# A change to a kernel

A Trainium2 kernel in raw Bass. Each change is traced through the code before it is run; then its result is given, and at the end why.

## The inputs

From the reference program:

~~~python
kernel_name = 'mk_conv_preact_d1_conv_nchw256_54c41c'
_drawn_inputs = setup_inputs
def setup_inputs(seed: int = 0):
    np.random.seed(seed)
    _w = jnp.asarray
    def _rec_inputs():
        import jax
        import jax.numpy as jnp
        _gk = jax.random.key(seed)
        x = -0.0003957 + 1 * jax.random.normal(jax.random.fold_in(_gk, 1), (64, 256, 28, 28), jnp.float32)
        return x
    x = _rec_inputs()
    def _L0_conv_setup():
        import jax, jax.numpy as jnp
        import numpy as np
        from jax import lax
        K = 8
        SCALE = 100.0
        @jax.custom_vjp
        def bin_w(x):
            return jnp.sign(x)
        def _bin_w_fwd(x):
            return (jnp.sign(x), None)
        def _bin_w_bwd(_, g):
            return (g,)
        bin_w.defvjp(_bin_w_fwd, _bin_w_bwd)
        @jax.custom_vjp
        def bin_a(x):
            return jnp.sign(x)
        def _bin_a_fwd(x):
            return (jnp.sign(x), x)
        def _bin_a_bwd(x, g):
            return (g * jnp.clip(2.0 - jnp.abs(2.0 * x), 0.0, None),)
        bin_a.defvjp(_bin_a_fwd, _bin_a_bwd)
        @jax.custom_vjp
        def sdp(m, z, rv):
            return (rv @ z)[0] + m
        def _sdp_fwd(m, z, rv):
            return ((rv @ z)[0] + m, rv)
        def _sdp_bwd(rv, g):
            grad_m = g
            grad_z = rv.T @ g[None, :] * np.sqrt(SCALE)
            return (grad_m, grad_z, jnp.zeros_like(rv))
        sdp.defvjp(_sdp_fwd, _sdp_bwd)
        def _forward(x, M, Z, alpha, rv):
            N = M.size
            m = M.reshape(N)
            z = Z.reshape(K, N)
            A = m * m + jnp.sum(z * z, axis=0) / SCALE
            inv = lax.rsqrt(A)
            m_used = m + lax.stop_gradient(m * inv - m)
            z_used = z + lax.stop_gradient(z * inv - z)
            w = sdp(m_used, z_used, rv)
            bw = bin_w(w).reshape(M.shape)
            ba = bin_a(x)
            out = lax.conv_general_dilated(ba, bw, window_strides=(1, 1), padding=((1, 1), (1, 1)), dimension_numbers=('NCHW', 'OIHW', 'NCHW'))
            return out * alpha
        key = jax.random.key(seed)
        k1, k2, k3, k4, k5 = jax.random.split(key, 5)
        x = jax.random.normal(k1, (64, 256, 28, 28), dtype=jnp.float32)
        M = jax.random.normal(k2, (256, 256, 3, 3), dtype=jnp.float32)
        Z = jax.random.normal(k3, (8, 256, 256, 3, 3), dtype=jnp.float32)
        alpha = jax.random.uniform(k4, (256, 1, 1), dtype=jnp.float32)
        rv = jax.random.normal(k5, (1, 8), dtype=jnp.float32) * np.float32(1.0 / np.sqrt(SCALE))
        return {'x': x, 'M': M, 'Z': Z, 'alpha': alpha, 'rv': rv}
    _L0_conv_all = _L0_conv_setup()
    _L0_conv_in = {k: v for k, v in _L0_conv_all.items() if k in ('M', 'Z', 'alpha', 'rv', )}
    del _L0_conv_all
    return {
        "x": x,
        "L0_conv_M": _L0_conv_in["M"],
        "L0_conv_Z": _L0_conv_in["Z"],
        "L0_conv_alpha": _L0_conv_in["alpha"],
        "L0_conv_rv": _L0_conv_in["rv"],
    }
def setup_inputs(seed=0):
    import zlib
    import numpy as np
    out = dict(_drawn_inputs(seed))
    spreads = {}
    factors = {}
    for name, (base, spread) in spreads.items():
        noise = np.random.default_rng([zlib.crc32(name.encode()), seed]).standard_normal(out[name].shape)
        drawn = base * np.exp(spread * noise) if base else spread * noise
        out[name] = jnp.asarray(drawn.astype(out[name].dtype))
    for name, factor in factors.items():
        out[name] = (out[name] * factor).astype(out[name].dtype)
    return out
~~~

## The kernel

This version passes the check below. Parts that the changes do not touch are left out, as marked.

~~~python
from contextlib import ExitStack
import concourse.bass as bass
from concourse import mybir
P = 128
ALU = mybir.AluOpType
ACT = mybir.ActivationFunctionType
BF16 = mybir.dt.bfloat16
F32 = mybir.dt.float32
F32R = mybir.dt.float32r
I32 = mybir.dt.int32
I16 = mybir.dt.int16
U16 = mybir.dt.uint16
GROUPS = 32
GN_EPS = 1e-5
# ... lines 15 to 28 stand in the diff
def conv_preact(nc, x, M, Z, alpha, rv, out):
    N, C, H, W = x.shape
# ... lines 31 to 41 stand in the diff
    CW = CB * TAPS
    UNITS = HALVES * CI // CB
    LOADS = UNITS // 2
    PARTS = P // CB
    GROUP_UNITS = UNITS // HALVES
    CPG = C // GROUPS
    INV_LAG = 2
    SIGN_LAG = 3
    BUILD_AT = GROUP_UNITS + SIGN_LAG
    TAP_ROUNDS = 3
    QUAD = 32
    KQ = P // QUAD
# ... lines 54 to 60 stand in the diff
    m_v = M.rearrange("o i a b -> o (i a b)")
    alpha_v = alpha.rearrange("(h p) a b -> h p (a b)", p=P)
    with ExitStack() as ctx:
        def sb(name, shape, dt):
            return ctx.enter_context(nc.sbuf_tensor(name, shape, dt))
        def psum(name, shape, dt):
# ... lines 67 to 85 stand in the diff
        one = sb("one", [P, P], F32)
        hundredth = sb("hundredth", [P, QUAD], F32)
        select = sb("select", [P, KQ, QUAD], F32)
# ... lines 89 to 108 stand in the diff
        stored = [sem(f"stored{i}") for i in range(SLOTS)]
        const_step = sem("const_step")
        borders_zero = sem("borders_zero")
        mix_step = sem("mix_step")
        z_squares_done = sem("z_squares_done")
        m_squares_done = sem("m_squares_done")
        q_done = sem("q_done")
# ... lines 116 to 122 left out
        act_sums_done = sem("act_sums_done")
        dve_sums_done = sem("dve_sums_done")
        bn_step = sem("bn_step")
        grp_done = sem("grp_done")
        grp_copied = sem("grp_copied")
        var_step = sem("var_step")
        var_done = sem("var_done")
        rstd_done = sem("rstd_done")
        shift_done = sem("shift_done")
        signs_done = sem("signs_done")
        first_done = sem("first_done")
        rest_done = sem("rest_done")
        part_done = sem("part_done")
        whole_done = sem("whole_done")
        low_done = sem("low_done")
        out_done = sem("out_done")
        def need(eng, s, value):
# ... lines 140 to 149 stand in the diff
            sp.dma_start(rv_sb[:], rv.to_broadcast([P, K])).then_inc(consts_loaded, 16)
            for h in range(HALVES):
                sp.dma_start(alpha_sb[:, h:h + 1], alpha_v[h]).then_inc(consts_loaded, 16)
            def load_weights(c):
                b, h = divmod(c, HALVES)
                need(sp, q_done, 2 * (c - ZR + 1))
                need(sp, z_squares_done, 2 * (c - ZR + 1))
                need(sp, m_squares_done, 2 * (c - ZR + 1))
                cols = slice(b * 2 * CW, (b + 1) * 2 * CW)
                for kq in range(K // KQ):
                    for j in range(KQ):
# ... lines 161 to 188 stand in the diff
                pe.wait_ge(z_loaded[c // 2 % ZR], Z_DMAS * (c // 2 // ZR + 1))
                need(pe, w_done, c - 2)
                cols = slice(c % 2 * CW, (c % 2 + 1) * CW)
                for kq in range(K // KQ):
                    for j in range(KQ):
                        pe.matmul(q_ps[c % 3][j * QUAD:(j + 1) * QUAD, 0:CW], mix[:, kq],
                                  z_sb[:, c // 2 % ZR, kq, j, cols], start=kq == 0, stop=False)
                for j in range(KQ):
                    mm = pe.matmul(q_ps[c % 3][j * QUAD:(j + 1) * QUAD, 0:CW], one[:, j * QUAD:(j + 1) * QUAD],
                                   m_sb[:, c // 2 % ZR, cols], start=False, stop=True)
                mm.then_inc(q_done, 1)
            def unit_a(c):
                pe.wait_ge(z_squares_done, c + 1)
                need(pe, inv_done, c - 1)
                for kq in range(K // KQ):
                    for j in range(KQ):
                        pe.matmul(a_ps[c % 2][j * QUAD:(j + 1) * QUAD, 0:CW], hundredth[:],
                                  z_sq[:, c % SQ, kq * KQ + j], start=kq == 0, stop=False)
                pe.wait_ge(m_squares_done, c + 1)
                for j in range(KQ):
                    mm = pe.matmul(a_ps[c % 2][j * QUAD:(j + 1) * QUAD, 0:CW], one[:, j * QUAD:(j + 1) * QUAD],
                                   m_sq[:, c % SQ], start=False, stop=True)
                mm.then_inc(a_done, 1)
            def pack_taps(ch):
                pe.wait_ge(w_sign_done, GROUP_UNITS * (ch + 1))
                v = [w_sign[:, ch, h].rearrange("p (i t) -> p t i", t=TAPS) for h in range(HALVES)]
                for g in range(TAP_ROUNDS):
                    n = ch * TAP_ROUNDS + g
                    if n >= 2:
                        pe.wait_ge(act_wts_done, n // 2)
                        need(pe, dve_wts_done, (n - 1) // 2)
                    for t in range(TAPS // TAP_ROUNDS):
                        tap = g * (TAPS // TAP_ROUNDS) + t
                        o = taps_ps[n % 2][:, t * P:(t + 1) * P]
                        pe.matmul(o, v[0][:, tap, :], ident[:, 0], start=t == 0, stop=False, skip_group_check=True)
# ... lines 224 to 251 stand in the diff
                unit_q(c)
                if c >= 1:
                    unit_a(c - 1)
# ... lines 255 to 276 stand in the diff
                act.wait_ge(z_loaded[c // 2 % ZR], Z_DMAS * (c // 2 // ZR + 1))
                need(act, a_done, c - SQ + 1)
                z = z_sb[:, c // 2 % ZR].rearrange("p q j f -> p (q j) f")[:, :, c % 2 * CW:(c % 2 + 1) * CW]
                nc.scalar.activation(z_sq[:, c % SQ], z, ACT.Square).then_inc(z_squares_done, 1)
            def unit_inv(c):
                act.wait_ge(a_done, c + 1)
                need(act, w_done, c - QR + 1)
                nc.scalar.activation(inv[:, c % QR], a_ps[c % 2][:, 0:CW],
                                     ACT.Abs_reciprocal_sqrt).then_inc(inv_done, 1)
            def unit_sign(c):
                act.wait_ge(w_done, c + 1)
                b, h = divmod(c // 2, HALVES)
                ch, slot = divmod(b * 2 + c % 2, PARTS)
                nc.scalar.activation(w_sign[:, ch, h, slot * CW:(slot + 1) * CW], w[:, c % QR],
                                     ACT.Sign).then_inc(w_sign_done, 1)
            def copy_taps(n):
                ch, g = divmod(n, TAP_ROUNDS)
                act.wait_ge(taps_done, n + 1)
# ... lines 295 to 329 stand in the diff
                    unit_inv(c - INV_LAG)
                if c >= SIGN_LAG:
                    unit_sign(c - SIGN_LAG)
# ... lines 333 to 369 stand in the diff
            def after(ins):
                made[0] += 1
                ins.then_inc(const_step, 1)
                pool.wait_ge(const_step, made[0])
            after(nc.gpsimd.memset(select[:], 0.0))
            for k in range(KQ):
                after(nc.gpsimd.affine_select(out=select[:, k], in_=select[:, k], compare_op=ALU.not_equal, fill=1.0,
                                              base=-k, pattern=[[-KQ, QUAD]], channel_multiplier=1))
# ... lines 378 to 381 left out
            after(nc.gpsimd.affine_select(out=hundredth[:], in_=hundredth[:], compare_op=ALU.is_ge, fill=0.0, base=0,
                                          pattern=[[-KQ, QUAD]], channel_multiplier=1))
            after(nc.gpsimd.affine_select(out=hundredth[:], in_=hundredth[:], compare_op=ALU.is_ge, fill=0.0,
                                          base=KQ - 1, pattern=[[KQ, QUAD]], channel_multiplier=-1))
            for k, value in enumerate((1.0, PACK + 1.0, -1.0)):
                after(nc.gpsimd.memset(ident[:, k], 0.0))
                after(nc.gpsimd.affine_select(out=ident[:, k], in_=ident[:, k], compare_op=ALU.not_equal, fill=value,
                                              base=0, pattern=[[-1, P]], channel_multiplier=1))
            v = average[:].rearrange("p (g c) -> p g c", c=CPG)
            after(nc.gpsimd.memset(average[:], 1.0 / CPG))
            after(nc.gpsimd.affine_select(out=v, in_=v, compare_op=ALU.is_ge, fill=0.0, base=0,
                                          pattern=[[-CPG, P // CPG], [0, CPG]], channel_multiplier=1))
# ... lines 394 to 413 stand in the diff
            dve.wait_ge(consts_loaded, 16 * (1 + HALVES))
            dve.wait_ge(const_step, 1 + KQ)
            for kq in range(K // KQ):
                nc.vector.tensor_scalar(mix[:, kq], select[:, 0], rv_sb[:, kq * KQ:kq * KQ + 1], None,
                                        ALU.mult).then_inc(mix_step, 1)
            for k in range(1, KQ):
                for kq in range(K // KQ):
                    dve.wait_ge(mix_step, (k - 1) * (K // KQ) + kq + 1)
                    nc.vector.scalar_tensor_tensor(out=mix[:, kq], in0=select[:, k],
                                                   scalar=rv_sb[:, kq * KQ + k:kq * KQ + k + 1], in1=mix[:, kq],
                                                   op0=ALU.mult, op1=ALU.add).then_inc(mix_step, 1)
            def unit_m_squares(c):
                dve.wait_ge(z_loaded[c // 2 % ZR], Z_DMAS * (c // 2 // ZR + 1))
                need(dve, a_done, c - SQ + 1)
                m = m_sb[:, c // 2 % ZR, c % 2 * CW:(c % 2 + 1) * CW]
                nc.vector.tensor_tensor(m_sq[:, c % SQ], m, m, ALU.mult).then_inc(m_squares_done, 1)
            def unit_w(c):
                dve.wait_ge(inv_done, c + 1)
                dve.wait_ge(q_done, c + 1)
                need(dve, w_sign_done, c - QR + 1)
                nc.vector.tensor_tensor(w[:, c % QR], q_ps[c % 3][:, 0:CW], inv[:, c % QR],
                                        ALU.mult).then_inc(w_done, 1)
            def copy_taps(n):
                ch, g = divmod(n, TAP_ROUNDS)
                dve.wait_ge(taps_done, n + 1)
# ... lines 439 to 498 stand in the diff
                    unit_w(c - INV_LAG)
# ... lines 500 to 545 stand in the diff
    import concourse.bacc as _bacc
    from concourse import mybir as _mybir
    from concourse.bass_utils import run_bass_kernel_spmd as _run
    nc = _bacc.Bacc("TRN2", target_bir_lowering=False, num_devices=1)
    arrays, args = {}, []
    for name in _INS:
# ... lines 552 to 558 left out
~~~

## The check

Each version is built for the chip and then run in the instruction-level simulator with its race detector on. The run must end, and the outputs must be finite and agree with the reference within bounds. A version can fail by a data race, a semaphore race, a deadlock, NaN or inf, wrong values, a read of memory that it has not written, or a refusal by the build. The simulator fills memory that was never written with NaN and refuses most reads of bytes that still belong to an earlier tile.

## Change 1, to the kernel above

~~~diff
--- before.py
+++ after.py
@@ -15,14 +15,12 @@
 Z_SCALE = 100.0
 PACK = 4095
 FRACTION = 65536.0
-SLOTS = 9
-LOAD_LEAD = 7
-STAT_LEAD = 3
-GROUP_LEAD = 2
-SIGN_LEAD = 1
-OUT_LAG = 2
-RING = 3
+TRI = 3
+BODY = 4
+TOP = 16
 SPLIT = 14
+STAT_LEAD = 2
+OWN_SLOTS = 4
 ZR = 3
 SQ = 2
 QR = 4
@@ -31,11 +29,17 @@
     K, CO, CI, KH, KW = Z.shape
     HALVES = C // P
     assert H == W and HALVES == 2 and CO == C and CI == C and KH == 3 and KW == 3
-    assert SLOTS % RING == 0 and N % SLOTS == 1 and N > 3 * SLOTS
+    TRIPLES = N // TRI
+    BODIES = TRIPLES // BODY
+    assert N % TRI == 1 and TRIPLES % BODY == 1 and BODIES > 3 and BODY % 2 == 0
     assert SPLIT * P < PACK / 2 and 9 * C - SPLIT * P < PACK / 2 and 9 * C * (PACK + 1) < 2 ** 24
     PIX = H * W
-    TR = H // 2
-    HALF_PIX = TR * W
+    HALF_PIX = PIX // 2
+    SIDE = (H - TOP) // 2
+    TILES = TRI + 2
+    TOP_PIX = TOP * W
+    SIDE_PIX = SIDE * W
+    SLOTS = TRI * BODY
     PH, PW = H + 2, W + 2
     TAPS = KH * KW
     CB = 32
@@ -54,7 +58,9 @@
     CONST_STEPS = 2 * 4 + 3 + 3 + 1 + KQ
     Z_DMAS = 16 * (K // KQ * KQ + 1)
     PRODUCTS = HALVES * TAPS
-    BODIES = N // SLOTS
+    EARLY = TRI * STAT_LEAD
+    Z_FLOATS = ZR * K * 2 * CW
+    X_FLOATS = max(SLOTS * HALVES * PIX, OWN_SLOTS * HALVES * PIX + Z_FLOATS)
     x_v = x.rearrange("n (h p) a b -> n p h (a b)", p=P)
     out_v = out.rearrange("n (h p) a b -> n p h (a b)", p=P)
     z_v = Z.rearrange("(q k) (h j o) i a b -> q h o k j (i a b)", k=KQ, j=KQ, o=QUAD)
@@ -67,19 +73,14 @@
             return ctx.enter_context(nc.psum_tensor(name, shape, dt))
         def sem(name):
             return ctx.enter_context(nc.semaphore(name))
-        x_sb = sb("x_sb", [P, SLOTS, HALVES, PIX], F32)
-        signs = sb("signs", [P, RING, HALVES, PH * PW], F32R)
+        x_flat = sb("x_sb", [P, X_FLOATS], F32)
+        signs = sb("signs", [P, 2 * TRI, HALVES, PH * PW], F32R)
         wts = sb("wts", [P, HALVES, TAPS, P], F32R)
-        z_sb = sb("z_sb", [P, ZR, K // KQ, KQ, 2 * CW], F32)
         m_sb = sb("m_sb", [P, ZR, 2 * CW], F32)
-        z_sq = sb("z_sq", [P, SQ, K, CW], F32)
         m_sq = sb("m_sq", [P, SQ, CW], F32)
-        inv = sb("inv", [P, QR, CW], F32)
-        w = sb("w", [P, QR, CW], F32)
-        w_sign = sb("w_sign", [P, HALVES, HALVES, PARTS * CW], BF16)
-        part = sb("part", [P, RING, PIX], I32)
-        whole = sb("whole", [P, PIX], I32)
-        low = sb("low", [P, PIX], F32)
+        part = sb("part", [P, TILES, 512], I32)
+        whole = sb("whole", [P, 2, TRI, PIX], I32)
+        low = sb("low", [P, 2, TRI, PIX], F32)
         rv_sb = sb("rv_sb", [P, K], F32)
         alpha_sb = sb("alpha_sb", [P, HALVES], F32)
         ident = sb("ident", [P, 3, P], BF16)
@@ -89,20 +90,30 @@
         mix = sb("mix", [P, K // KQ, QUAD], F32)
         average = sb("average", [P, P], F32)
         unread = sb("unread", [P, 2, PIX], BF16)
-        bn = sb("bn", [P, RING, 2, 6], F32)
-        chan = sb("chan", [P, RING, 4], F32)
-        grp = sb("grp", [P, RING, 4], F32)
-        mean_sq = sb("mean_sq", [P, RING, 2], F32)
-        var = sb("var", [P, RING, 2], F32)
-        var_eps = sb("var_eps", [P, RING, 2], F32)
-        rstd = sb("rstd", [P, RING, 2], F32)
-        shift = sb("shift", [P, RING, 2], F32)
-        conv_ps = [psum(f"conv_ps{i}", [P, 2, 512], F32) for i in range(RING)]
+        bn = sb("bn", [P, TRI, 4, 6], F32)
+        chan = sb("chan", [P, BODY, TRI, 4], F32)
+        grp = sb("grp", [P, BODY, TRI, 4], F32)
+        mean_sq = sb("mean_sq", [P, BODY, TRI, 2], F32)
+        var = sb("var", [P, BODY, TRI, 2], F32)
+        var_eps = sb("var_eps", [P, BODY, TRI, 2], F32)
+        rstd = sb("rstd", [P, BODY, TRI, 2], F32)
+        shift = sb("shift", [P, BODY, TRI, 2], F32)
+        x_sb = x_flat[:, 0:SLOTS * HALVES * PIX].rearrange("p (s h f) -> p s h f", h=HALVES, f=PIX)
+        z_sb = x_flat[:, OWN_SLOTS * HALVES * PIX:OWN_SLOTS * HALVES * PIX + Z_FLOATS].rearrange(
+            "p (r q j f) -> p r q j f", r=ZR, q=K // KQ, j=KQ)
+        z_sq = whole[:].bitcast(F32).rearrange("p r t f -> p (r t f)")[:, 0:SQ * K * CW].rearrange(
+            "p (r k f) -> p r k f", r=SQ, k=K)
+        low_flat = low[:].rearrange("p r t f -> p (r t f)")
+        inv = low_flat[:, 0:QR * CW].rearrange("p (r f) -> p r f", r=QR)
+        w = low_flat[:, QR * CW:2 * QR * CW].rearrange("p (r f) -> p r f", r=QR)
+        w_sign = low_flat[:, 2 * QR * CW:2 * QR * CW + HALVES * PARTS * CW].bitcast(BF16).rearrange(
+            "p (c h f) -> p c h f", c=HALVES, h=HALVES)
+        conv_ps = [psum(f"conv_ps{i}", [P, 512], F32) for i in range(TILES)]
         grp_ps = psum("grp_ps", [P, 512], F32)
-        wt_ps = psum("wt_ps", [P, 512], F32)
-        q_ps = [conv_ps[0][:, 0], conv_ps[0][:, 1], conv_ps[1][:, 0]]
-        a_ps = [conv_ps[1][:, 1], conv_ps[2][:, 0]]
-        taps_ps = [wt_ps[:], conv_ps[2][:, 1]]
+        wt_ps = [psum(f"wt_ps{i}", [P, 512], F32) for i in range(2)]
+        q_ps = conv_ps[0:3]
+        a_ps = conv_ps[3:5]
+        taps_ps = wt_ps
         consts_loaded = sem("consts_loaded")
         z_loaded = [sem(f"z_loaded{i}") for i in range(ZR)]
         x_loaded = [sem(f"x_loaded{i}") for i in range(SLOTS)]
@@ -140,10 +151,28 @@
             if not (isinstance(value, int) and value <= 0):
                 eng.wait_ge(s, value)
         def bodies(eng, body):
-            body(0, SLOTS, True, False)
+            body(0, BODY, True, False)
             with eng.Fori(1, BODIES - 1, 1) as r:
-                body(r, SLOTS, False, False)
-            body(BODIES - 1, SLOTS + N % SLOTS, False, True)
+                body(r, BODY, False, False)
+            body(BODIES - 1, BODY + 1, False, True)
+        def width(t, last):
+            return 1 if last and t == BODY + 1 else 0 if last and t > BODY + 1 else TRI
+        def slot_of(t, j):
+            return (TRI * t + j) % SLOTS
+        def laps(t, j):
+            return (TRI * t + j) // SLOTS
+        def columns(b):
+            return TOP_PIX if b < TRI else TRI * SIDE_PIX if b < TILES else 2 * SIDE_PIX
+        def bank(b):
+            return b if b < TILES else 1
+        def flat_tile(v, b):
+            return v if b < TRI or b == TILES else v.rearrange("p (j f) -> p j f", j=TRI)
+        def image_tile(v, b):
+            if b < TRI:
+                return v[:, b, 0:TOP_PIX]
+            if b == TILES:
+                return v[:, 0, TOP_PIX:PIX]
+            return v[:, :, TOP_PIX + (b - TRI) * SIDE_PIX:TOP_PIX + (b - TRI + 1) * SIDE_PIX]
         block = ctx.enter_context(nc.Block())
         @block.sync
         def _(sp):
@@ -161,28 +190,35 @@
                         sp.dma_start(z_sb[:, c % ZR, kq, j],
                                      z_v[kq, h, :, :, j, cols]).then_inc(z_loaded[c % ZR], 16)
                 sp.dma_start(m_sb[:, c % ZR], m_v[h * P:(h + 1) * P, cols]).then_inc(z_loaded[c % ZR], 16)
-            def load(r, s, first):
-                lap, slot = divmod(s, SLOTS)
-                if not (first and lap == 0):
-                    sp.wait_ge(stored[slot], (r + lap) * 16)
-                sp.dma_start(x_sb[:, slot], x_v[r * SLOTS + s]).then_inc(x_loaded[slot], 16)
-            def store(r, s):
-                sp.wait_ge(out_done, (r * SLOTS + s + 1) * HALVES)
-                sp.dma_start(out_v[r * SLOTS + s], x_sb[:, s % SLOTS]).then_inc(stored[s % SLOTS], 16)
+            def load(r, t, j, first):
+                if not (first and laps(t, j) == 0):
+                    sp.wait_ge(stored[slot_of(t, j)], (r + laps(t, j)) * 16)
+                sp.dma_start(x_sb[:, slot_of(t, j)], x_v[r * SLOTS + TRI * t + j]).then_inc(x_loaded[slot_of(t, j)], 16)
+            def store(r, t, j):
+                sp.wait_ge(out_done, (r * SLOTS + TRI * t + j + 1) * HALVES)
+                sp.dma_start(out_v[r * SLOTS + TRI * t + j], x_sb[:, slot_of(t, j)]).then_inc(stored[slot_of(t, j)], 16)
             for c in range(LOADS):
                 load_weights(c)
                 if c == LOADS - 4:
-                    load(0, 0, True)
-            for s in range(1, LOAD_LEAD):
-                load(0, s, True)
+                    load(0, 0, 0, True)
+            for i in range(1, SLOTS):
+                if i == OWN_SLOTS:
+                    sp.wait_ge(q_done, UNITS)
+                    sp.wait_ge(z_squares_done, UNITS)
+                load(0, i // TRI, i % TRI, True)
             def body(r, count, first, last):
-                for s in range(count):
-                    store(r, s)
-                    if s + LOAD_LEAD < count or not last:
-                        load(r, s + LOAD_LEAD, first)
+                for t in range(count):
+                    store(r, t, 0)
+                    store(r, t, 1)
+                    if width(t + BODY, last) > 0:
+                        load(r, t + BODY, 0, first)
+                    store(r, t, 2)
+                    for j in range(1, width(t + BODY, last)):
+                        load(r, t + BODY, j, first)
             bodies(sp, body)
-            for s in range(SLOTS):
-                sp.wait_ge(stored[s], 16 * (BODIES + (1 if s < N % SLOTS else 0)))
+            store(BODIES - 1, BODY + 1, 0)
+            for n in range(SLOTS):
+                sp.wait_ge(stored[n], 16 * len(range(n, N, SLOTS)))
         @block.tensor
         def _(pe):
             def unit_q(c):
@@ -224,28 +260,35 @@
                         pe.matmul(o, v[1][:, tap, :], ident[:, 1], start=False, stop=False, skip_group_check=True)
                         mm = pe.matmul(o, v[1][:, tap, :], ident[:, 2], start=False, stop=True, skip_group_check=True)
                     mm.then_inc(taps_done, 1)
-            def group(i, s):
-                pe.wait_ge(act_sums_done, 2 * (i + 1))
-                pe.wait_ge(dve_sums_done, i + 1)
-                need(pe, grp_copied, i)
-                pe.matmul(grp_ps[:, 0:4], average[:], chan[:, s % RING], start=True, stop=True).then_inc(grp_done, 1)
-            def products(s, n0, n1):
+            def group(g, t, j0, j1, images):
+                need(pe, act_sums_done, (images - EARLY) * 2)
+                pe.wait_ge(dve_sums_done, images)
+                need(pe, grp_copied, g)
+                pe.matmul(grp_ps[:, 0:4 * (j1 - j0)], average[:],
+                          chan[:, t % BODY, j0:j1].rearrange("p j k -> p (j k)"), start=True,
+                          stop=True).then_inc(grp_done, 1)
+            def products(t, b, n0, n1):
                 for n in range(n0, n1):
                     ch, tap = divmod(n, TAPS)
                     kh, kw = divmod(tap, KW)
-                    v = signs[:, s % RING, ch].rearrange("p (a b) -> p a b", b=PW)
-                    for t in range(2):
-                        mm = pe.matmul(conv_ps[s % RING][:, t, 0:HALF_PIX], wts[:, ch, tap],
-                                       v[:, t * TR + kh:(t + 1) * TR + kh, kw:kw + W], start=n == 0,
-                                       stop=n == PRODUCTS - 1, skip_group_check=True)
+                    v = signs[:, t % 2 * TRI:(t % 2 + 1) * TRI, ch].rearrange("p j (a b) -> p j a b", b=PW)
+                    if b < TRI:
+                        e = v[:, b, kh:kh + TOP, kw:kw + W]
+                    elif b == TILES:
+                        e = v[:, 0, TOP + kh:H + kh, kw:kw + W]
+                    else:
+                        row = TOP + (b - TRI) * SIDE + kh
+                        e = v[:, :, row:row + SIDE, kw:kw + W]
+                    mm = pe.matmul(conv_ps[bank(b)][:, 0:columns(b)], wts[:, ch, tap], e, start=n == 0,
+                                   stop=n == PRODUCTS - 1, skip_group_check=True)
                 return mm
-            def first_products(i, s):
-                pe.wait_ge(signs_done, (i + 1) * HALVES)
-                need(pe, low_done, i - RING + 1)
-                products(s, 0, SPLIT).then_inc(first_done, 1)
-            def rest_products(i, s):
-                pe.wait_ge(part_done, i + 1)
-                products(s, SPLIT, PRODUCTS).then_inc(rest_done, 1)
+            def first_products(k, t, b, signed, number):
+                pe.wait_ge(signs_done, (k * TRI + signed) * HALVES)
+                need(pe, low_done, number - TILES + 1)
+                products(t, b, 0, SPLIT).then_inc(first_done, 1)
+            def rest_products(t, b, number):
+                pe.wait_ge(part_done, number + 1)
+                products(t, b, SPLIT, PRODUCTS).then_inc(rest_done, 1)
             pe.wait_ge(const_step, CONST_STEPS)
             pe.wait_ge(mix_step, K)
             for c in range(UNITS):
@@ -255,22 +298,29 @@
                 if c == BUILD_AT:
                     pack_taps(0)
                 if c == UNITS - 4:
-                    group(0, 0)
+                    group(0, 0, 0, 1, 1)
             unit_a(UNITS - 1)
             pack_taps(1)
-            group(1, 1)
+            group(1, 0, 1, TRI, TRI)
             pe.wait_ge(act_wts_done, HALVES * TAP_ROUNDS // 2)
             pe.wait_ge(dve_wts_done, HALVES * TAP_ROUNDS // 2)
             def body(r, count, first, last):
-                for s in range(count):
-                    i = r * SLOTS + s
-                    first_products(i, s)
-                    if s + GROUP_LEAD < count or not last:
-                        group(i + GROUP_LEAD, s + GROUP_LEAD)
-                    if not (first and s == 0):
-                        rest_products(i - 1, s - 1)
+                for t in range(count):
+                    k = r * BODY + t
+                    for b in range(TILES):
+                        number = k * TILES + b
+                        first_products(k, t, b, min(b + 1, TRI), number)
+                        if b == (3 if first and t == 0 else 0) and width(t + 1, last) > 0:
+                            group(k + 2, t + 1, 0, width(t + 1, last), k * TRI + TRI + width(t + 1, last))
+                        if not (first and t == 0 and b == 0):
+                            rest_products(t if b > 0 else t - 1, b - 1 if b > 0 else TILES - 1, number - 1)
             bodies(pe, body)
-            rest_products(N - 1, SLOTS + N % SLOTS - 1)
+            number = TRIPLES * TILES
+            first_products(TRIPLES, BODY + 1, 0, 1, number)
+            rest_products(BODY, TILES - 1, number - 1)
+            first_products(TRIPLES, BODY + 1, TILES, 1, number + 1)
+            rest_products(BODY + 1, 0, number)
+            rest_products(BODY + 1, TILES, number + 1)
         @block.scalar
         def _(act):
             def unit_squares(c):
@@ -295,35 +345,35 @@
                 nt = TAPS // TAP_ROUNDS
                 nc.scalar.activation(wts[:, ch, g * nt:(g + 1) * nt].rearrange("p t o -> p (t o)"),
                                      taps_ps[n % 2][:, 0:nt * P], ACT.Copy).then_inc(act_wts_done, 1)
-            def sums(r, s):
-                lap, slot = divmod(s, SLOTS)
-                act.wait_ge(x_loaded[slot], (r + lap + 1) * 16)
-                need(act, act_sums_done, (r * SLOTS + s) * 2)
-                nc.scalar.activation(unread[:, 0], x_sb[:, slot, 0], ACT.Copy, scale=1.0 / PIX,
-                                     accum_out=chan[:, s % RING, 0:1]).then_inc(act_sums_done, 1)
-                nc.scalar.activation(unread[:, 1], x_sb[:, slot, 0], ACT.Square, scale=1.0 / W,
-                                     accum_out=chan[:, s % RING, 1:2]).then_inc(act_sums_done, 1)
-            def copy_group(i, s):
-                act.wait_ge(grp_done, i + 1)
-                nc.scalar.activation(grp[:, s % RING], grp_ps[:, 0:4], ACT.Copy).then_inc(grp_copied, 1)
-            def deviation(i, s):
-                act.wait_ge(var_done, i + 1)
-                nc.scalar.activation(rstd[:, s % RING], var_eps[:, s % RING],
+            def sums(r, t, j):
+                act.wait_ge(x_loaded[slot_of(t, j)], (r + laps(t, j) + 1) * 16)
+                need(act, act_sums_done, (r * SLOTS + TRI * t + j - EARLY) * 2)
+                x0 = x_sb[:, slot_of(t, j), 0]
+                nc.scalar.activation(unread[:, 0], x0, ACT.Copy, scale=1.0 / PIX,
+                                     accum_out=chan[:, t % BODY, j, 0:1]).then_inc(act_sums_done, 1)
+                nc.scalar.activation(unread[:, 1], x0, ACT.Square, scale=1.0 / W,
+                                     accum_out=chan[:, t % BODY, j, 1:2]).then_inc(act_sums_done, 1)
+            def copy_group(g, t, j0, j1):
+                act.wait_ge(grp_done, g + 1)
+                nc.scalar.activation(grp[:, t % BODY, j0:j1].rearrange("p j k -> p (j k)"),
+                                     grp_ps[:, 0:4 * (j1 - j0)], ACT.Copy).then_inc(grp_copied, 1)
+            def deviation(g, t, j0, j1):
+                act.wait_ge(var_done, g + 1)
+                nc.scalar.activation(rstd[:, t % BODY, j0:j1], var_eps[:, t % BODY, j0:j1],
                                      ACT.Abs_reciprocal_sqrt).then_inc(rstd_done, 1)
-            def image_signs(i, s):
-                act.wait_ge(shift_done, i + 1)
-                need(act, rest_done, i - RING + 1)
+            def image_signs(k, g, t, j):
+                act.wait_ge(shift_done, g + 1)
+                need(act, rest_done, (k - 1) * TILES)
                 for h in range(HALVES):
-                    o = signs[:, s % RING, h].rearrange("p (a b) -> p a b", b=PW)[:, 1:H + 1, 1:W + 1]
-                    nc.scalar.activation(o, x_sb[:, s % SLOTS, h].rearrange("p (a b) -> p a b", b=W), ACT.Sign,
-                                         bias=shift[:, s % RING, h:h + 1],
-                                         scale=rstd[:, s % RING, h:h + 1]).then_inc(signs_done, 1)
-            def fraction(i, s):
-                act.wait_ge(first_done, i + 1)
-                need(act, whole_done, i - RING + 1)
-                nc.scalar.activation(part[:, s % RING].rearrange("p (t f) -> p t f", t=2),
-                                     conv_ps[s % RING][:, :, 0:HALF_PIX], ACT.Copy, scale=-FRACTION / PACK,
-                                     bias=FRACTION / 2).then_inc(part_done, 1)
+                    o = signs[:, t % 2 * TRI + j, h].rearrange("p (a b) -> p a b", b=PW)[:, 1:H + 1, 1:W + 1]
+                    nc.scalar.activation(o, x_sb[:, slot_of(t, j), h].rearrange("p (a b) -> p a b", b=W), ACT.Sign,
+                                         bias=shift[:, t % BODY, j, h:h + 1],
+                                         scale=rstd[:, t % BODY, j, h:h + 1]).then_inc(signs_done, 1)
+            def fraction(b, number):
+                act.wait_ge(first_done, number + 1)
+                need(act, whole_done, number - TILES + 1)
+                nc.scalar.activation(part[:, bank(b), 0:columns(b)], conv_ps[bank(b)][:, 0:columns(b)], ACT.Copy,
+                                     scale=-FRACTION / PACK, bias=FRACTION / 2).then_inc(part_done, 1)
             for c in range(UNITS):
                 unit_squares(c)
                 if c >= INV_LAG:
@@ -333,37 +383,48 @@
                 if c == BUILD_AT:
                     copy_taps(0)
                     copy_taps(2)
-                if c == UNITS - 5:
-                    sums(0, 0)
                 if c == UNITS - 3:
-                    copy_group(0, 0)
+                    copy_group(0, 0, 0, 1)
                 if c == UNITS - 2:
-                    deviation(0, 0)
+                    deviation(0, 0, 0, 1)
                     act.wait_ge(borders_zero, 1)
-                    image_signs(0, 0)
+                    image_signs(0, 0, 0, 0)
             unit_inv(UNITS - 2)
             unit_sign(UNITS - 3)
             unit_inv(UNITS - 1)
             unit_sign(UNITS - 2)
             unit_sign(UNITS - 1)
-            sums(0, 1)
             copy_taps(4)
-            copy_group(1, 1)
-            deviation(1, 1)
-            sums(0, 2)
+            copy_group(1, 0, 1, TRI)
+            deviation(1, 0, 1, TRI)
+            image_signs(0, 1, 0, 1)
             def body(r, count, first, last):
-                for s in range(count):
-                    i = r * SLOTS + s
-                    if s + SIGN_LEAD < count or not last:
-                        image_signs(i + SIGN_LEAD, s + SIGN_LEAD)
-                    if s + GROUP_LEAD < count or not last:
-                        copy_group(i + GROUP_LEAD, s + GROUP_LEAD)
-                    if s + STAT_LEAD < count or not last:
-                        sums(r, s + STAT_LEAD)
-                    if s + GROUP_LEAD < count or not last:
-                        deviation(i + GROUP_LEAD, s + GROUP_LEAD)
-                    fraction(i, s)
+                for t in range(count):
+                    k = r * BODY + t
+                    start = first and t == 0
+                    later, then = width(t + STAT_LEAD, last), width(t + 1, last)
+                    for b in range(TILES):
+                        if start and b == 0:
+                            fraction(0, 0)
+                            image_signs(0, 1, 0, 2)
+                            continue
+                        if b < later:
+                            sums(r, t + STAT_LEAD, b)
+                        fraction(b, k * TILES + b)
+                        if b == (3 if start else 0):
+                            copy_group(k + 2, t + 1, 0, then)
+                        if b == (4 if start else 1):
+                            deviation(k + 2, t + 1, 0, then)
+                        if start and b == 2:
+                            sums(r, t + STAT_LEAD, 0)
+                        if not start and 2 <= b < 2 + then:
+                            image_signs(k + 1, k + 2, t + 1, b - 2)
+                    if start:
+                        for j in range(TRI):
+                            image_signs(k + 1, k + 2, t + 1, j)
             bodies(act, body)
+            fraction(0, TRIPLES * TILES)
+            fraction(TILES, TRIPLES * TILES + 1)
         @block.gpsimd
         def _(pool):
             made = [0]
@@ -394,20 +455,20 @@
             after(nc.gpsimd.affine_select(out=v, in_=v, compare_op=ALU.is_ge, fill=0.0, base=CPG - 1,
                                           pattern=[[CPG, P // CPG], [0, CPG]], channel_multiplier=-1))
             nc.gpsimd.memset(signs[:].bitcast(F32), 0.0).then_inc(borders_zero, 1)
-            def variance(i, s):
-                pool.wait_ge(grp_copied, i + 1)
-                k = s % RING
-                n = i * 2
-                mean = grp[:, k, 0:4:2]
-                nc.gpsimd.tensor_tensor(mean_sq[:, k], mean, mean, ALU.mult).then_inc(var_step, 1)
-                pool.wait_ge(var_step, n + 1)
-                nc.gpsimd.tensor_tensor(var[:, k], grp[:, k, 1:4:2], mean_sq[:, k], ALU.subtract).then_inc(var_step, 1)
-            for s in range(GROUP_LEAD):
-                variance(s, s)
+            def variance(g, t, j0, j1):
+                pool.wait_ge(grp_copied, g + 1)
+                v = slice(j0, j1)
+                mean = grp[:, t % BODY, v, 0:4:2]
+                nc.gpsimd.tensor_tensor(mean_sq[:, t % BODY, v], mean, mean, ALU.mult).then_inc(var_step, 1)
+                pool.wait_ge(var_step, g * 2 + 1)
+                nc.gpsimd.tensor_tensor(var[:, t % BODY, v], grp[:, t % BODY, v, 1:4:2], mean_sq[:, t % BODY, v],
+                                        ALU.subtract).then_inc(var_step, 1)
+            variance(0, 0, 0, 1)
+            variance(1, 0, 1, TRI)
             def body(r, count, first, last):
-                for s in range(count):
-                    if s + GROUP_LEAD < count or not last:
-                        variance(r * SLOTS + s + GROUP_LEAD, s + GROUP_LEAD)
+                for t in range(count):
+                    if width(t + 1, last) > 0:
+                        variance(r * BODY + t + 2, t + 1, 0, width(t + 1, last))
             bodies(pool, body)
         @block.vector
         def _(dve):
@@ -439,60 +500,73 @@
                 nt = TAPS // TAP_ROUNDS
                 nc.vector.tensor_copy(wts[:, ch, g * nt:(g + 1) * nt].rearrange("p t o -> p (t o)"),
                                       taps_ps[n % 2][:, 0:nt * P]).then_inc(dve_wts_done, 1)
-            def sums(r, s, first_output=None, second_output=None, third_output=None):
-                lap, slot = divmod(s, SLOTS)
-                dve.wait_ge(x_loaded[slot], (r + lap + 1) * 16)
-                k = s % RING
-                n = (r * SLOTS + s) * 3
-                nc.vector.bn_stats(bn[:, k, 0], x_sb[:, slot, 1, 0:HALF_PIX]).then_inc(bn_step, 1)
-                if first_output:
-                    first_output()
-                nc.vector.bn_stats(bn[:, k, 1], x_sb[:, slot, 1, HALF_PIX:PIX]).then_inc(bn_step, 1)
+            def sums_of_both(i):
+                t, j = divmod(i, TRI)
+                dve.wait_ge(x_loaded[i], 16)
+                v, c = bn[:, j], chan[:, t, j]
+                for h in range(HALVES):
+                    for a in range(2):
+                        nc.vector.bn_stats(v[:, 2 * h + a],
+                                           x_sb[:, i, h, a * HALF_PIX:(a + 1) * HALF_PIX]).then_inc(bn_step, 1)
+                dve.wait_ge(bn_step, i * 6 + 4)
+                for h in range(HALVES):
+                    nc.vector.bn_aggr(c[:, 2 * h:2 * h + 2],
+                                      v[:, 2 * h:2 * h + 2].rearrange("p c k -> p (c k)")).then_inc(bn_step, 1)
+                dve.wait_ge(bn_step, i * 6 + 6)
+                for h in range(HALVES):
+                    ins = nc.vector.scalar_tensor_tensor(out=c[:, 2 * h + 1:2 * h + 2], in0=c[:, 2 * h:2 * h + 1],
+                                                         scalar=c[:, 2 * h:2 * h + 1], in1=c[:, 2 * h + 1:2 * h + 2],
+                                                         op0=ALU.mult, op1=ALU.add)
+                ins.then_inc(dve_sums_done, 1)
+            def sums(r, t, j, between):
+                dve.wait_ge(x_loaded[slot_of(t, j)], (r + laps(t, j) + 1) * 16)
+                c = chan[:, t % BODY, j]
+                n = EARLY * 6 + (r * SLOTS + TRI * t + j - EARLY) * 3
+                for a in range(2):
+                    nc.vector.bn_stats(bn[:, j, a], x_sb[:, slot_of(t, j), 1, a * HALF_PIX:(a + 1) * HALF_PIX]
+                                       ).then_inc(bn_step, 1)
                 dve.wait_ge(bn_step, n + 2)
-                if second_output:
-                    second_output()
-                nc.vector.bn_aggr(chan[:, k, 2:4], bn[:, k].rearrange("p c k -> p (c k)")).then_inc(bn_step, 1)
-                if third_output:
-                    third_output()
+                between()
+                nc.vector.bn_aggr(c[:, 2:4], bn[:, j, 0:2].rearrange("p c k -> p (c k)")).then_inc(bn_step, 1)
                 dve.wait_ge(bn_step, n + 3)
-                nc.vector.scalar_tensor_tensor(out=chan[:, k, 3:4], in0=chan[:, k, 2:3],
-                                               scalar=chan[:, k, 2:3], in1=chan[:, k, 3:4],
+                nc.vector.scalar_tensor_tensor(out=c[:, 3:4], in0=c[:, 2:3], scalar=c[:, 2:3], in1=c[:, 3:4],
                                                op0=ALU.mult, op1=ALU.add).then_inc(dve_sums_done, 1)
-            def bounded(i, s):
-                dve.wait_ge(var_step, (i + 1) * 2)
-                nc.vector.tensor_scalar(var_eps[:, s % RING], var[:, s % RING], 0.0, GN_EPS, ALU.max,
+            def bounded(g, t, j0, j1):
+                dve.wait_ge(var_step, (g + 1) * 2)
+                nc.vector.tensor_scalar(var_eps[:, t % BODY, j0:j1], var[:, t % BODY, j0:j1], 0.0, GN_EPS, ALU.max,
                                         ALU.add).then_inc(var_done, 1)
-            def negative_mean(i, s):
-                dve.wait_ge(rstd_done, i + 1)
-                k = s % RING
-                nc.vector.scalar_tensor_tensor(out=shift[:, k], in0=grp[:, k, 0:4:2], scalar=-1.0,
-                                               in1=rstd[:, k], op0=ALU.mult, op1=ALU.mult).then_inc(shift_done, 1)
-            def pixels(v):
-                return v.rearrange("p (t f) -> p t f", t=2)
-            def high_sum(i, s):
-                dve.wait_ge(rest_done, i + 1)
-                dve.wait_ge(part_done, i + 1)
-                need(dve, out_done, i * HALVES)
-                fractions = part[:, s % RING].bitcast(U16)[:, 0:2 * PIX:2]
-                nc.vector.scalar_tensor_tensor(out=pixels(whole[:]), in0=conv_ps[s % RING][:, :, 0:HALF_PIX],
-                                               scalar=FRACTION / PACK, in1=pixels(fractions), op0=ALU.mult,
+            def negative_mean(g, t, j0, j1):
+                dve.wait_ge(rstd_done, g + 1)
+                nc.vector.scalar_tensor_tensor(out=shift[:, t % BODY, j0:j1], in0=grp[:, t % BODY, j0:j1, 0:4:2],
+                                               scalar=-1.0, in1=rstd[:, t % BODY, j0:j1], op0=ALU.mult,
+                                               op1=ALU.mult).then_inc(shift_done, 1)
+            def high(v):
+                return v.bitcast(I16)[..., 1::2]
+            def high_sum(k, t, b, number):
+                dve.wait_ge(rest_done, number + 1)
+                need(dve, out_done, (k - 1) * TRI * HALVES)
+                fractions = part[:, bank(b), 0:columns(b)].bitcast(U16)[:, 0::2]
+                nc.vector.scalar_tensor_tensor(out=image_tile(whole[:, t % 2], b),
+                                               in0=flat_tile(conv_ps[bank(b)][:, 0:columns(b)], b),
+                                               scalar=FRACTION / PACK, in1=flat_tile(fractions, b), op0=ALU.mult,
                                                op1=ALU.add).then_inc(whole_done, 1)
-            def high(t):
-                return t[:].bitcast(I16)[:, 1:2 * PIX:2]
-            def low_sum(i, s):
-                dve.wait_ge(whole_done, i + 1)
-                nc.vector.scalar_tensor_tensor(out=pixels(low[:]), in0=pixels(high(whole)), scalar=-float(PACK),
-                                               in1=conv_ps[s % RING][:, :, 0:HALF_PIX], op0=ALU.mult,
+            def low_sum(k, t, b, number):
+                dve.wait_ge(whole_done, number + 1)
+                nc.vector.scalar_tensor_tensor(out=image_tile(low[:, t % 2], b),
+                                               in0=image_tile(high(whole[:, t % 2]), b), scalar=-float(PACK),
+                                               in1=flat_tile(conv_ps[bank(b)][:, 0:columns(b)], b), op0=ALU.mult,
                                                op1=ALU.add).then_inc(low_done, 1)
-            def high_output(i, s):
-                nc.vector.scalar_tensor_tensor(out=x_sb[:, s % SLOTS, 1], in0=high(whole), scalar=alpha_sb[:, 1:2],
-                                               in1=x_sb[:, s % SLOTS, 1], op0=ALU.mult,
-                                               op1=ALU.add).then_inc(out_done, 1)
-            def low_output(i, s):
-                dve.wait_ge(low_done, i + 1)
-                nc.vector.scalar_tensor_tensor(out=x_sb[:, s % SLOTS, 0], in0=low[:], scalar=alpha_sb[:, 0:1],
-                                               in1=x_sb[:, s % SLOTS, 0], op0=ALU.mult,
-                                               op1=ALU.add).then_inc(out_done, 1)
+            def tile_sums(k, t, b, number, between=None):
+                high_sum(k, t, b, number)
+                if between:
+                    between()
+                low_sum(k, t, b, number)
+            def outputs(t, j, tiles):
+                dve.wait_ge(low_done, tiles)
+                for h, v in ((1, high(whole[:, t % 2, j])), (0, low[:, t % 2, j])):
+                    o = x_sb[:, slot_of(t, j), h]
+                    nc.vector.scalar_tensor_tensor(out=o, in0=v, scalar=alpha_sb[:, h:h + 1], in1=o, op0=ALU.mult,
+                                                   op1=ALU.add).then_inc(out_done, 1)
             for c in range(UNITS):
                 unit_m_squares(c)
                 if c >= INV_LAG:
@@ -500,46 +574,53 @@
                 if c == BUILD_AT:
                     copy_taps(1)
                 if c == UNITS - 5:
-                    sums(0, 0)
+                    sums_of_both(0)
                 if c == UNITS - 2:
-                    bounded(0, 0)
-                    negative_mean(0, 0)
+                    bounded(0, 0, 0, 1)
+                    negative_mean(0, 0, 0, 1)
             unit_w(UNITS - 2)
+            sums_of_both(1)
             unit_w(UNITS - 1)
-            sums(0, 1)
+            sums_of_both(2)
             copy_taps(3)
             copy_taps(5)
-            bounded(1, 1)
-            negative_mean(1, 1)
-            sums(0, 2)
+            bounded(1, 0, 1, TRI)
+            negative_mean(1, 0, 1, TRI)
+            for i in range(TRI, EARLY):
+                sums_of_both(i)
             def body(r, count, first, last):
-                for s in range(count):
-                    i = r * SLOTS + s
-                    before = (i - OUT_LAG, s - OUT_LAG)
-                    ready = not (first and s < OUT_LAG)
-                    if ready:
-                        high_sum(*before)
-                    if s + GROUP_LEAD < count or not last:
-                        bounded(i + GROUP_LEAD, s + GROUP_LEAD)
-                    if s + STAT_LEAD < count or not last:
-                        if ready:
-                            sums(r, s + STAT_LEAD, lambda: low_sum(*before), lambda: high_output(*before),
-                                 lambda: low_output(*before))
-                        else:
-                            sums(r, s + STAT_LEAD)
-                    elif ready:
-                        low_sum(*before)
-                        high_output(*before)
-                        low_output(*before)
-                    if s + GROUP_LEAD < count or not last:
-                        negative_mean(i + GROUP_LEAD, s + GROUP_LEAD)
+                for t in range(count):
+                    k = r * BODY + t
+                    start = first and t == 0
+                    later, then = width(t + STAT_LEAD, last), width(t + 1, last)
+                    end = k * TILES
+                    for b in range(TILES):
+                        if b >= 2:
+                            tile_sums(k, t, b - 2, end + b - 2)
+                        elif not start and b == 0 and later > 0:
+                            sums(r, t + STAT_LEAD, 0, lambda: tile_sums(k - 1, t - 1, TRI, end - 2))
+                        elif not start:
+                            tile_sums(k - 1, t - 1, b + TRI, end + b - 2)
+                        if not start and 1 <= b < 1 + TRI:
+                            outputs(t - 1, b - 1, end)
+                        if b == (3 if start else 1):
+                            bounded(k + 2, t + 1, 0, then)
+                        if b == (4 if start else 2):
+                            negative_mean(k + 2, t + 1, 0, then)
+                        if start and b == 4:
+                            sums(r, t + STAT_LEAD, 0, lambda: None)
+                    for j in range(1, later):
+                        sums(r, t + STAT_LEAD, j, lambda: None)
             bodies(dve, body)
-            for s in range(OUT_LAG, 0, -1):
-                i, k = N - s, SLOTS + N % SLOTS - s
-                high_sum(i, k)
-                low_sum(i, k)
-                high_output(i, k)
-                low_output(i, k)
+            end = TRIPLES * TILES
+            for b in (TRI, TRI + 1):
+                tile_sums(TRIPLES - 1, BODY, b, end - TILES + b)
+            outputs(BODY, 0, end)
+            tile_sums(TRIPLES, BODY + 1, 0, end)
+            outputs(BODY, 1, end)
+            tile_sums(TRIPLES, BODY + 1, TILES, end + 1)
+            outputs(BODY, 2, end)
+            outputs(BODY + 1, 0, end + 2)
 _INS = ['x', 'L0_conv_M', 'L0_conv_Z', 'L0_conv_alpha', 'L0_conv_rv']
 def kernel(**inputs):
     import numpy as _np
~~~

### Trace

1. Hunks in order.
 - Constants: SLOTS becomes TRI*BODY; STAT_LEAD=2, OWN_SLOTS=4, TOP=16.
 - Derived sizes: N=64 gives TRIPLES=21, BODIES=5, SIDE=6, TILES=5, TOP_PIX=448, SIDE_PIX=168, SLOTS=12, EARLY=6.
 - Buffers: `x_flat` carries `x_sb` and `z_sb`; `whole` carries `z_sq`; `low` carries `inv`, `w`, `w_sign`; `part` is per tile.
 - PSUM: five conv banks, `grp_ps`, two `wt_ps`.
 - Helpers: `width`, `slot_of`, `laps`, `columns`, `bank`, tile views.
 - SP: `load`/`store` per triple; slots 4 and up wait on `q_done` and `z_squares_done`.
 - PE: `group` over several images, tiles instead of images, new tail.
 - ACT: `sums` only from image 6 on, `image_signs`, `fraction`, new body order with a special first triple.
 - Pool: `variance` over ranges.
 - DVE: `sums_of_both` for images 0 to 5, `sums` after, tile sums and outputs.

2. Space. `x_flat` is max(18816, 6272+13824)=20096 floats, 80384 bytes. With signs 43200, wts 9216, m_sb 6912, m_sq 2304, part 10240, whole and low 37632, and about 7000 of small buffers, the total is near 197000 bytes. The Trainium skill's SBUF page gives about 208 KiB usable, so this fits. PSUM is 5+1+2=8 banks, exactly full. The widest tile is 3*168=504 fp32, within one bank.

3. Do the aliases fit? `z_sq` is 2*8*288=4608 floats inside the 4704 of `whole`. `inv`+`w`+`w_sign` is 1152+1152+2304=4608 floats inside `low`. `z_sb` begins at float 6272, exactly where slot 4 begins. All fit.

4. Can x loads overwrite live z data? Slots 0 to 3 lie below 6272. For i=4, SP executes `sp.wait_ge(q_done, UNITS)` and `sp.wait_ge(z_squares_done, UNITS)`. The two readers of `z_sb` are `unit_q` and `unit_squares`, and both have finished at 16. Closed by those two waits.

5. Can `whole`/`low` be overwritten early? The first write is `high_sum`, behind `dve.wait_ge(rest_done, number + 1)`. PE reaches that point only after `pack_taps(1)`, which waits for all 16 `w_sign_done`, and after `unit_a(15)`, the last reader of `z_sq`. Conv banks 0 to 4 as `q_ps`/`a_ps`: the last readers are `unit_w(15)` and `unit_inv(15)`, both before `unit_sign(15)` through `w_done`. Ordered.

6. Prologue, do the waits meet? PE at c=12 issues `group(0, 0, 0, 1, 1)`: `need(pe, act_sums_done, (1-6)*2)` is skipped and `dve_sums_done>=1` comes from `sums_of_both(0)` at c=11. ACT copies at c=13, Pool does `variance`, DVE `bounded` at c=14, ACT `deviation`, DVE `negative_mean`, ACT `image_signs(0,0,0,0)`. Afterwards `group(1, 0, 1, TRI, TRI)` needs three DVE sums, issued by `sums_of_both(1)` and `(2)` before `copy_taps(3)`. ACT then does `copy_taps(4)`, `copy_group`, `deviation`, `image_signs(0,1,0,1)`. Nothing stalls here.

7. `bn_step` in `sums_of_both(i)`: four increments, wait i*6+4, two more, wait i*6+6. Six images end at 36, and `sums` starts at `n = EARLY * 6 + (... - EARLY) * 3` =36 for image 6. The counts agree. Of the two closing `scalar_tensor_tensor` only the second increments. They write different columns, and the skill's PSUM page calls VectorE's queue strict FIFO, so the later completion stands for both.

8. ACT body, first trip: r=0, t=0, start=True, later=width(2)=3. At b=0: `fraction(0, 0)` waits `first_done>=1`, which PE supplies; `image_signs(0, 1, 0, 2)`; `continue`. So the `if b < later: sums(...)` for b=0 is not executed.
 At b=1: `sums(0, 2, 1)`. Its image is 0*12+3*2+1=7. It waits `x_loaded[7]>=16`, which arrives, then runs `need(act, act_sums_done, (r * SLOTS + TRI * t + j - EARLY) * 2)` = (7-6)*2 = 2.
 Is 2 available? `act_sums_done` is incremented only in ACT's `sums`. The prologue calls of `sums` on ACT are removed by the diff (`sums(0, 0)`, `sums(0, 1)`, `sums(0, 2)` all go). The value is 0.

9. Where does image 6 get its sums on ACT? At `if start and b == 2: sums(r, t + STAT_LEAD, 0)`, placed after `sums(0,2,1)`, `fraction(1,1)`, `sums(0,2,2)` (which needs 4) and `fraction(2,2)` in the same ACT stream. ACT waits at 2 for increments that only its own later instructions produce. `need` skips only an integer at or below 0, and 2 is not, so the wait is emitted. No other engine touches the semaphore; PE's `group` merely waits on it.

10. Consequences. `fraction(1, 1)` is never issued, so `part_done` stops at 1. PE gets through `rest_products` for tile 0, then stalls at `pe.wait_ge(part_done, 2)` for tile 1. DVE handles tile 0 and then waits on `rest_done>=2`. SP waits at `store(0, 0, 0)` for `out_done`. The stall is permanent on every schedule.

11. DVE for comparison: in the first triple it runs `sums(..., 0)` at b=4 and then j=1, 2, so its `n` runs 36, 39, 42 in order. Only ACT's order disagrees with its counter. On a later trip, such as r=1, t=0, ACT calls b=0, 1, 2 in order and the count would hold; the first triple alone is wrong.

12. Remaining places. Chan reuse: triple k+2 overwrites triple k-2's cells, long since read by `group` and copied. Matmul moving operands have at most three free dims, 3 by 6 by 28. `high` indexes `[..., 1::2]` on a bitcast view; whether the builder takes that is not shown, and nothing printed speaks against it. No race was found in the prologue, where the machine gets before the stall.

13. Weighing: the only fault found is certain, an ACT wait on `act_sums_done>=2` ahead of the only instructions that could raise it. The forecast is a deadlock in the first triple of the first body.

Verdict before the run: it deadlocks (chance of passing: 3 in 100).

### Result

The version deadlocked.

~~~text
DeadlockException: Deadlock detected!
simulate(): machine quiescent with 65 timeline(s) still parked — deadlock:
  core 0 I-1067: parked on SemWait { wait: SyncWait { sync_type: semaphore, id: 153, ant_name: Some("part_done"), wait_mode: sem_ge_imm, wait_value: Some(2), wait_reg: None }, receive_overhead_ns: 29 }
  core 0 I-1085: parked on Device
~~~

## Trying a fix

Steps 8 to 10 found this fault. The parked wait on "part_done" for 2 is PE's in `rest_products` for tile 1: ACT never issues `fraction(1, 1)`, held by its own `act_sums_done` wait. With the counts as they stand, a repair must issue images 6, 7, 8 in that order.

~~~diff
--- before.py
+++ after.py
@@ -409,5 +409,5 @@
                             image_signs(0, 1, 0, 2)
                             continue
-                        if b < later:
+                        if not start and b < later:
                             sums(r, t + STAT_LEAD, b)
                         fraction(b, k * TILES + b)
@@ -416,6 +416,6 @@
                         if b == (4 if start else 1):
                             deviation(k + 2, t + 1, 0, then)
-                        if start and b == 2:
-                            sums(r, t + STAT_LEAD, 0)
+                        if start and b >= 2:
+                            sums(r, t + STAT_LEAD, b - 2)
                         if not start and 2 <= b < 2 + then:
                             image_signs(k + 1, k + 2, t + 1, b - 2)
~~~

In the first triple ACT now issues images 6, 7 and 8 at b=2, 3 and 4, with needs 0, 2 and 4, each met by the calls before it. Their loads are issued before SP's body, so no new cycle arises. The 6 increments that `group(3, ...)` awaits come before the next triple. No buffer changes. The remaining risk is a hidden fault in the steady loop or the tail, whose counts agree when recounted. Chance of passing: 88 in 100.

The patched version passed the check.

The run confirms the repair in the simulator; the patched version was not run on a chip. The patch cures the fault: in the first triple ACT's three `sums` follow their own counts, and no wait is loosened. It gives up only the earlier places of images 7 and 8, now after `fraction(3, 3)` and `fraction(4, 4)`. The two hunks were tested together, neither alone. Moving the call for image 6 to `b == 0`, ahead of `continue`, would also put the three calls in order; that was not run.

## Why change 1 failed

The rule, from the code: a counted wait must follow, on an in-order queue, those instructions of the same queue whose increments it counts, unless another engine supplies them. Here only ACT's `sums` raises `act_sums_done`. Before the change ACT summed images 0, 1 and 2 in the prologue and the rest in sequence, so each count was already reachable. A chip would hang likewise; not run.

The trace in hindsight. The forecast was right, and by the real cause. Steps 8 and 9 decided it, and step 10 foretold the reported wait. Recounted: 80384 bytes for `x_flat`, 4608 of 4704 floats in both aliases, `n` of 36, 39, 42 on DVE, and 24 at r=1, t=0 on ACT all hold. Step 12 left open whether the builder takes `[..., 1::2]` on a bitcast view; the failing version was built and simulated, so it does. No second fault showed: the patched version passed.

To carry over. When the first trip of a software pipeline gets a special order, list the calls that share a counted semaphore in issue order and check that each one's required count is reached by calls already issued or by increments from elsewhere, above all after prologue calls are removed.
